# A change to a kernel

A Trainium2 kernel in raw Bass. Each change is traced through the code before it is run; then its result is given, and at the end why.

## The inputs

From the reference program:

~~~python
kernel_name = 'mk_gnn_ffn_d4_gnn_r32_854a38'
~~~

The reference program's inputs, by name, type and shape:

~~~text
x: float32 [3125, 256]
src: int32 [53125]
dst: int32 [53125]
edge_attr_2: float32 [53125, 2]
node_vec1: float32 [3125, 1]
L0_gnn_W1_l: float32 [256, 256]
L0_gnn_W1_r: float32 [256, 256]
L0_gnn_b1: float32 [256]
L0_gnn_W2_l: float32 [256, 256]
L0_gnn_W2_r: float32 [256, 256]
L0_gnn_b2: float32 [256]
L0_ffn_W_fx: float32 [256, 512]
L0_ffn_b_fx: float32 [512]
L0_ffn_W_x: float32 [256, 512]
L0_ffn_b_x: float32 [512]
L0_ffn_W_slice: float32 [64, 64]
L0_ffn_b_slice: float32 [64]
L0_ffn_W_q: float32 [64, 64]
L0_ffn_W_k: float32 [64, 64]
L0_ffn_W_v: float32 [64, 64]
L0_ffn_W_out: float32 [512, 256]
L0_ffn_b_out: float32 [256]
L0_ffn_temperature: float32 [1, 8, 1, 1]
L1_gnn_W1: float32 [256, 256]
L1_gnn_b1: float32 [256]
L1_gnn_W2: float32 [256, 256]
L1_gnn_b2: float32 [256]
L1_gnn_W3: float32 [256, 256]
L1_gnn_b3: float32 [256]
L1_ffn_gamma: float32 [256]
L1_ffn_beta: float32 [256]
L1_ffn_Wr: float32 [256, 8]
L1_ffn_br: float32 [8]
L1_ffn_W1: float32 [8, 256, 512]
L1_ffn_b1: float32 [8, 512]
L1_ffn_W2: float32 [8, 512, 256]
L1_ffn_b2: float32 [8, 256]
L2_gnn_W1: float32 [512, 256]
L2_gnn_b1: float32 [256]
L2_gnn_W2: float32 [1024, 256]
L2_gnn_b2: float32 [256]
L2_gnn_gamma: float32 [256]
L2_gnn_beta: float32 [256]
L2_ffn_Wr: float32 [256, 8]
L2_ffn_br: float32 [8]
L2_ffn_W1: float32 [8, 256, 512]
L2_ffn_b1: float32 [8, 512]
L2_ffn_W2: float32 [8, 512, 256]
L2_ffn_b2: float32 [8, 256]
L2_ffn_gamma: float32 [256]
L2_ffn_beta: float32 [256]
L3_gnn_w1_l: float32 [256, 256]
L3_gnn_w1_r: float32 [256, 256]
L3_gnn_b1: float32 [256]
L3_gnn_w2_l: float32 [256, 256]
L3_gnn_w2_r: float32 [256, 256]
L3_gnn_b2: float32 [256]
L3_ffn_Wr: float32 [256, 8]
L3_ffn_br: float32 [8]
L3_ffn_W1: float32 [8, 256, 256]
L3_ffn_b1: float32 [8, 256]
L3_ffn_g1: float32 [8, 256]
L3_ffn_be1: float32 [8, 256]
L3_ffn_m1: float32 [8, 256]
L3_ffn_v1: float32 [8, 256]
L3_ffn_W2: float32 [8, 256, 256]
L3_ffn_b2: float32 [8, 256]
L3_ffn_g2: float32 [8, 256]
L3_ffn_be2: float32 [8, 256]
L3_ffn_m2: float32 [8, 256]
L3_ffn_v2: float32 [8, 256]
L3_ffn_Wo: float32 [8, 256, 256]
L3_ffn_bo: float32 [8, 256]
~~~

## The kernel

This version passes the check below. Parts that the changes do not touch are left out, as marked.

~~~python
from contextlib import ExitStack, contextmanager
from math import ceil
import numpy as np
import concourse.bass as bass
from concourse import mybir
F32 = mybir.dt.float32
F32R = mybir.dt.float32r
F16 = mybir.dt.float16
BF16 = mybir.dt.bfloat16
I32 = mybir.dt.int32
U32 = mybir.dt.uint32
ALU = mybir.AluOpType
# ... lines 13 to 15 left out
ds = bass.ds
N = 3125
D = 256
P = 128
KD = D // P
# ... lines 21 to 23 left out
CH = 392
NCH = 8
NP = CH * NCH
# ... lines 27 to 30 left out
AW = NP + WIN // 2
# ... lines 32 to 36 left out
EG = 416
EU = 16
SLOTS = 8
AHEAD = 4
# ... lines 41 to 62 left out
class Machine:
    def __init__(self, nc, stack, ins, out):
# ... lines 65 to 69 left out
        self.degree = sb("degree", [P, AW])
        self.onehot = sb("onehot", [P, 1536])
# ... lines 72 to 83 left out
        self.count = sb("count", [P, P])
# ... lines 85 to 88 left out
        self.small = sb("small", [P, 320])
        self.banks = [stack.enter_context(nc.psum_tensor(f"bank{i}", [P, 512], F32)) for i in range(8)]
        self.fetched = [stack.enter_context(nc.semaphore(f"fetched{s}")) for s in range(EU)]
# ... lines 92 to 97 left out
        self.yT = self.sb("activations", [P, KD, NP])
        self.xT = self.sb("residual", [P, KD, NP])
    @contextmanager
    def room(self, words=BIG, split=0):
        with ExitStack() as stack:
# ... lines 103 to 106 left out
            else:
                self.gathered = stack.enter_context(self.nc.sbuf_tensor(f"gathered{self.rooms}", [P, SLOTS, D], F32))
# ... lines 109 to 123 left out
    def sums(self):
        return self.part(0, 6, AW)
    REG = 4 * AW
@contextmanager
def phase(m, *names):
# ... lines 129 to 131 left out
        block = stack.enter_context(m.nc.Block())
# ... lines 133 to 135 left out
                def _(eng):
                    eng.nop()
        @block.sync
        def _(sp):
            for s in stale:
                sp.sem_clear(s)
# ... lines 142 to 146 left out
        before, m.stale = m.stale, []
# ... lines 148 to 153 left out
class Steps:
    def __init__(self, eng, sem):
        self.eng, self.sem, self.n = eng, sem, 0
    def __call__(self, ins):
        ins.then_inc(self.sem, 1)
        self.n += 1
        self.eng.wait_ge(self.sem, self.n)
def tile_at(i, u, width, per):
    return ds(i * (width * per) + u * width, width)
def setup(m, lo, key):
# ... lines 164 to 174 left out
    with phase(m, "loaded", "pool_step", "dst_ready", "base_ready", "dve_step") as \
            (block, loaded, pool_step, dst_ready, base_ready, dve_step):
        @block.sync
        def _(sp):
            sp.dma_start(dst, ins["dst"]).then_inc(loaded, 16)
            sp.dma_start(m.src[:, :], ins["src"]).then_inc(loaded, 16)
            sp.dma_start(m.edge_w[:, 0:EG], ins["edge_w"]).then_inc(loaded, 16)
            sp.dma_start(m.vecs[:, :], ins["vecs"]).then_inc(loaded, 16)
            sp.wait_ge(loaded, 64)
# ... lines 184 to 206 left out
        def _(act):
            act.wait_ge(loaded, 64)
            act.wait_ge(pool_step, 1)
            nc.scalar.activation(m.edge_abs[:, :], m.edge_w[:, :], ACT.Abs)
        @block.vector
        def _(dve):
# ... lines 213 to 221 left out
            for bound, sign in ((TP - 0.5, 1.0), (-0.5, -1.0)):
                step(nc.vector.scalar_tensor_tensor(lo[:, 0:EG], key[:, 0:EG], -float(TP), src_f, ALU.mult, ALU.add))
                step(nc.vector.tensor_scalar(off, lo[:, 0:EG], bound, sign, ALU.is_gt if sign > 0 else ALU.is_lt,
                                             ALU.mult))
                step(nc.vector.tensor_tensor(key[:, 0:EG], key[:, 0:EG], off, ALU.add))
            step(nc.vector.scalar_tensor_tensor(lo[:, 0:EG], key[:, 0:EG], -float(TP), src_f, ALU.mult, ALU.add))
# ... lines 228 to 232 left out
                                                ALU.is_lt, ALU.mult))
            nc.vector.tensor_reduce(m.spans[:, 0:1], real, AX, ALU.max)
            step(nc.vector.tensor_scalar(base_f[0:1, :], neg_base[0:1, :], -1.0, None, ALU.mult))
            step(nc.vector.tensor_copy(m.base[:, :], base_f[0:1, :]))
def key_count(m):
    return m.onehot[:, 1200:1200 + KEYS // 2].bitcast(F16)
def build_counts(m, counts, lo, key, hot):
# ... lines 240 to 265 stand in the diff
                        s = b % 2 * AHEAD + k
                        last = nc.tensor.matmul(m.banks[s][:, 0:KEYS], src_hot[:, s, :], key_hot[:, s, :],
                                                start=True, stop=True)
# ... lines 269 to 285 stand in the diff
            dve.wait_ge(cleared, 2)
            dve.sem_inc(added, 2 * AHEAD)
            with dve.Fori(0, EG // EU) as i:
                for k in range(EU):
                    s, half = k % SLOTS, k // SLOTS
                    if s == 0:
                        dve.wait_ge(staged, i * 2 + half + 1)
# ... lines 293 to 307 stand in the diff
            (block, stored, ones_ready, multiplied, taken, spans_ready, dve_step):
        @block.sync
        def _(sp):
            for h in range(2):
                for t in range(0, NT, 5):
                    sp.dma_start(m.counts[h, t:t + 5].rearrange("t p n -> p t n"),
                                 counts[0:TP, t:t + 5, h * HALF:(h + 1) * HALF]).then_inc(stored, 16)
            sp.wait_ge(stored, 16 * 10)
        @block.tensor
        def _(pe):
            pe.wait_ge(ones_ready, 1)
            for c in range(NCH):
                for t in range(NT):
                    last = nc.tensor.matmul(m.banks[c][:, 0:CH], ones, counts[:, t, c * CH:(c + 1) * CH],
                                            start=t == 0, stop=t == NT - 1)
                last.then_inc(multiplied, 1)
        @block.gpsimd
        def _(pool):
            nc.gpsimd.memset(ones, 1.0).then_inc(ones_ready, 1)
            pool.wait_ge(taken, 1)
            nc.gpsimd.partition_all_reduce(m.spans[:, 1:2], m.spans[:, 0:1], P, RMAX).then_inc(spans_ready, 1)
        @block.vector
        def _(dve):
            step = Steps(dve, dve_step)
            for c in range(NCH):
# ... lines 333 to 335 left out
            nc.vector.tensor_reduce(m.spans[:, 2:3], degree, AX, ALU.max).then_inc(taken, 1)
# ... lines 337 to 346 left out
def general_sums(m, weighted=False):
    nc, ins = m.nc, m.ins
    nw = 3 if weighted else 1
    W = nw * DT
# ... lines 351 to 357 left out
    if not weighted:
        hi, lo, back = reg(W // 2).bitcast(BF16), reg(W // 2).bitcast(BF16), reg(W)
    with phase(m, "loaded", "dve_step") as (block, loaded, dve_step):
        @block.sync
        def _(sp):
            sp.dma_start(raw.bitcast(I32), ins["dst"]).then_inc(loaded, 16)
        @block.vector
        def _(dve):
            nc.vector.tensor_copy(src_f, m.src[:, :])
            dve.wait_ge(loaded, 16)
            nc.vector.tensor_copy(rel, raw.bitcast(I32))
    with nc.Fori(0, 2) as h, nc.Fori(0, NDT) as j:
        with phase(m) as (block,):
            @block.vector
            def _(dve):
                nc.vector.tensor_copy(src_rel, src_f)
                nc.vector.memset(acc, 0.0)
        with nc.Fori(0, NT) as t:
            with phase(m, "made", "multiplied", "dve_step", "acc_ready", "block_ready", "rows_loaded", "stored") as \
                    (block, made, multiplied, dve_step, acc_ready, block_ready, rows_loaded, stored):
                @block.sync
                def _(sp):
                    if weighted:
                        sp.dma_start(rows[0:TP, :], m.table[ds(t * TP, TP), :]).then_inc(rows_loaded, 16)
# ... lines 382 to 388 left out
                def _(pe):
                    bank = m.banks[0][:, 0:W]
                    nc.tensor.matmul(bank, m.zeros[:, 0:P], m.zeros[:, 0:W], start=True, stop=False)
                    with pe.Fori(0, EG // 2) as i:
                        for u in range(2):
                            pe.wait_ge(made, i * 2 + u + 1)
                            nc.tensor.matmul(bank, hot[:, u, 0:P], hot[:, u, P:], start=False, stop=False,
                                             skip_group_check=True).then_inc(multiplied, 1)
# ... lines 397 to 407 left out
                def _(dve):
                    dve.sem_inc(multiplied, 2)
                    with dve.Fori(0, EG // 2) as i:
                        for u in range(2):
# ... lines 412 to 418 left out
                            nc.vector.tensor_scalar(hot[:, u, P:P + DT], m.count[:, 0:DT], rel[:, c], None,
                                                    ALU.is_equal).then_inc(made, 1)
# ... lines 421 to 424 left out
                    if not weighted:
# ... lines 426 to 428 left out
                        nc.vector.tensor_tensor(lo, block_sums, back, ALU.subtract).then_inc(block_ready, 1)
# ... lines 430 to 452 left out
        def _(sp):
            with sp.Fori(0, NT // TU) as i:
                for u in range(TU):
                    sp.wait_ge(transposed, i * TU + u + 1)
                    sp.dma_start(stage[0:TP, u, :], rows[ds(i * (TU * TP) + u * TP, TP), :])\
                        .then_inc(row_loaded[u], 16)
        @block.gpsimd
        def _(pool):
            nc.gpsimd.memset(to[:, :, N:NP], 0.0)
# ... lines 462 to 473 left out
        def _(dve):
            dve.sem_inc(evacuated, TU)
            with dve.Fori(0, NT // TU) as i:
                for u in range(TU):
                    dve.wait_ge(transposed, i * TU + u + 1 + TU)
                    nc.vector.tensor_copy(to[:, :, tile_at(i, u, TP, TU)],
                                          m.banks[u][:, 0:KD * TP].rearrange("p (k n) -> p k n", k=KD))\
                        .then_inc(evacuated, 1)
def store_rows(m, of, rows):
    nc = m.nc
    cols = m.part(0, TU, KD, TP)
    tile = m.part(TU * KD * TP, TU, D)
    with phase(m, "staged", "transposed", *[f"row_stored{u}" for u in range(TU)], "evacuated") as \
            (block, staged, transposed, *row_stored, evacuated):
        @block.scalar
        def _(act):
            with act.Fori(0, NT // TU) as i:
                for u in range(TU):
                    act.wait_ge(transposed, i * TU + u + 1)
                    nc.scalar.copy(cols[:, u, :, :], of[:, :, tile_at(i, u, TP, TU)]).then_inc(staged, 1)
        @block.tensor
        def _(pe):
            pe.sem_inc(transposed, TU)
            with pe.Fori(0, NT // TU) as i:
                for u in range(TU):
                    pe.wait_ge(staged, i * TU + u + 1)
# ... lines 500 to 505 left out
        def _(dve):
            dve.sem_inc(evacuated, TU)
            with dve.Fori(0, NT // TU) as i:
                for u in range(TU):
                    dve.wait_ge(transposed, i * TU + u + 1 + TU)
                    dve.wait_ge(row_stored[u], i * 16 + 16)
                    nc.vector.tensor_copy(tile[0:TP, u, :], m.banks[u][0:TP, 0:D]).then_inc(evacuated, 1)
# ... lines 513 to 526 left out
def invert_degrees(m):
    nc = m.nc
    ROWS = NDT * 4
    small = m.small[0:ROWS, 0:3 * (NP // ROWS)].rearrange("p (j n) -> p j n", j=3)
    of, inverse, root = small[:, 0, :], small[:, 1, :], small[:, 2, :]
    with phase(m, "degrees_out", "loaded", "dve_step", "rooted", "computed", "stored") as \
            (block, degrees_out, loaded, dve_step, rooted, computed, stored):
        @block.sync
        def _(sp):
            sp.dma_start(m.inverses[0:1, :], m.degree[0:1, 0:NP]).then_inc(degrees_out, 16)
            sp.wait_ge(degrees_out, 16)
            sp.dma_start(of, m.inverses[0].rearrange("(p n) -> p n", p=ROWS)).then_inc(loaded, 16)
            sp.wait_ge(computed, 1)
            for j, v in ((INVERSE, inverse), (INVERSE_ROOT, root)):
                sp.dma_start(m.inverses[j].rearrange("(p n) -> p n", p=ROWS), v).then_inc(stored, 16)
            sp.wait_ge(stored, 32)
        @block.scalar
        def _(act):
            act.wait_ge(dve_step, 1)
            nc.scalar.activation(root, root, ACT.Sqrt).then_inc(rooted, 1)
        @block.vector
        def _(dve):
            step = Steps(dve, dve_step)
            dve.wait_ge(loaded, 16)
            step(nc.vector.tensor_scalar(root, of, 1.0, None, ALU.add))
            step(nc.vector.tensor_scalar(inverse, of, 1.0, None, ALU.max))
            step(nc.vector.reciprocal(inverse, inverse))
            dve.wait_ge(rooted, 1)
            nc.vector.reciprocal(root, root).then_inc(computed, 1)
def layer_norm(m, of, to, gamma=None, beta=None, add_to=None, row=None):
# ... lines 557 to 562 left out
    with phase(m, "mean_ready", "centred", "squared", "var_ready", "root_ready", "normed", "scaled", "dve_step",
# ... lines 564 to 567 left out
        def _(sp):
            if row is not None:
                sp.dma_start(degree_row(m), m.inverses[row].partition_broadcast(P)).then_inc(row_loaded, 16)
                sp.wait_ge(row_loaded, 16)
        @block.gpsimd
        def _(pool):
            with pool.Fori(0, NCH // LU) as i:
                for u in range(LU):
                    cols = tile_at(i, u, CH, LU)
                    pool.wait_ge(mean_ready, i * LU + u + 1)
                    pool.sem_inc(pool_claimed, 1)
                    nc.gpsimd.tensor_tensor(pair[:, u, :], of[:, 0, cols], of[:, 1, cols], ALU.add)\
                        .then_inc(paired, 1)
                for u in range(LU):
                    pool.wait_ge(squared, i * LU + u + 1)
                    pool.sem_inc(pool_claimed, 1)
# ... lines 584 to 615 left out
        def _(dve):
            dve.sem_inc(centred, LU)
            dve.sem_inc(normed, LU)
            with dve.Fori(0, NCH // LU) as i:
# ... lines 620 to 626 left out
                for u in range(LU):
                    cols = tile_at(i, u, CH, LU)
                    dve.wait_ge(root_ready, i * LU + u + 1 + LU)
                    nc.vector.reciprocal(root[:, u, :], root[:, u, :]).then_inc(dve_step, 1)
                    dve.wait_ge(dve_step, i * LU + u + 1)
# ... lines 632 to 645 left out
def turn_rows(m, of):
    nc = m.nc
    cols = m.part(0, TU, KD, TP)
    rows = row_tiles(m)
    with phase(m, "staged", "transposed", "evacuated") as (block, staged, transposed, evacuated):
        @block.scalar
        def _(act):
            with act.Fori(0, NT // TU) as i:
                for u in range(TU):
                    act.wait_ge(transposed, i * TU + u + 1)
                    nc.scalar.copy(cols[:, u, :, :], of[:, :, tile_at(i, u, TP, TU)]).then_inc(staged, 1)
# ... lines 657 to 668 left out
        def _(dve):
            dve.sem_inc(evacuated, TU)
            with dve.Fori(0, NT // TU) as i:
                for u in range(TU):
                    dve.wait_ge(transposed, i * TU + u + 1 + TU)
                    nc.vector.tensor_copy(one_tile(rows, i, u), m.banks[u][0:TP, 0:D]).then_inc(evacuated, 1)
# ... lines 675 to 680 left out
def count_product(m, counts, first, with_self=False):
    nc = m.nc
    sums = m.sums
# ... lines 684 to 693 left out
        def _(sp):
            for h in range(2):
                with sp.Fori(0, NT // TU) as i:
                    for u in range(TU):
                        sp.wait_ge(act_ready, h * NT + i * TU + u + 1)
                        sp.wait_ge(dve_ready, h * NT + i * TU + u + 1)
                        sp.dma_start(stream[0:TP, u, :], counts[h][ds(i * TU + u, 1)].rearrange("a p n -> p (a n)"))\
                            .then_inc(counts_loaded[u], 16)
# ... lines 702 to 770 left out
def weighted_sums(m):
# ... lines 772 to 774 left out
    W = 3 * WIN
# ... lines 776 to 780 left out
    with phase(m, "staged", "made", "multiplied", "added", "cleared", "slot_claimed", "edges_staged", "half_claimed") as \
            (block, staged, made, multiplied, added, cleared, slot_claimed, edges_staged, half_claimed):
        @block.scalar
        def _(act):
            nc.scalar.copy(m.part(4 * AW, 32, AW // 8), repeat_first(m.zeros[:, :], 32)).then_inc(cleared, 1)
            with act.Fori(0, EG // EU) as i:
                for h in range(2):
                    act.wait_ge(made, i * EU + h * SLOTS + 1)
                    nc.scalar.copy(m.base_cols[:, h, :], m.base[:, ds(i * EU + h * SLOTS, SLOTS)])
                    for j, of in enumerate((m.dst_rel, m.edge_abs, m.edge_w)):
                        last = nc.scalar.copy(edge_cols[:, h, j, :], of[:, ds(i * EU + (h + 1) * SLOTS, SLOTS)])
                    last.then_inc(edges_staged, 1)
        @block.gpsimd
        def _(pool):
            with pool.Fori(0, EG // EU) as i:
                for k in range(EU):
                    s = k % SLOTS
                    if s == 0:
                        pool.wait_ge(multiplied, i * (EU // AHEAD) + (k - SLOTS) // AHEAD + DONE)
                        pool.sem_inc(slot_claimed, 1)
                        nc.gpsimd.tensor_copy(m.src_cols[:, k // SLOTS, :], m.src[:, ds(i * EU + k, SLOTS)])\
                            .then_inc(staged, 1)
                        pool.wait_ge(staged, i * 2 + k // SLOTS + 1)
# ... lines 804 to 809 left out
        def _(pe):
            pe.sem_inc(multiplied, DONE)
            with pe.Fori(0, EG // EU) as i:
                for k in range(EU):
                    s = k % SLOTS
                    if k % AHEAD == 0:
                        pe.wait_ge(made, i * EU + k + AHEAD)
                        pe.wait_ge(added, i * EU + k + AHEAD)
# ... lines 818 to 827 left out
        def _(dve):
            def make(o, rel, size, weight):
# ... lines 830 to 832 left out
                nc.vector.tensor_scalar(hot[:, o, 1, :], m.count[:, 0:WIN], rel, size,
                                        ALU.is_equal, ALU.mult).then_inc(made, 1)
            for k in range(SLOTS):
                make(k, *(of[:, k:k + 1] for of in (m.dst_rel, m.edge_abs, m.edge_w)))
            nc.vector.memset(all_sums[:, 0:4, :], 0.0).then_inc(cleared, 1)
            dve.wait_ge(cleared, 2)
            dve.sem_inc(added, SLOTS)
            with dve.Fori(0, EG // EU) as i:
                for k in range(EU):
                    s, half = k % SLOTS, k // SLOTS
                    if s == 0:
                        dve.wait_ge(edges_staged, i * 2 + half + 1)
                        dve.sem_inc(half_claimed, 1)
                    at = dve.value_load(m.base_cols[0:1, half, s:s + 1], min_val=0, max_val=N - 1)
                    if k % AHEAD == 0:
                        dve.wait_ge(multiplied, i * (EU // AHEAD) + k // AHEAD + 1 + DONE)
                    dve.wait_ge(added, i * EU + k + SLOTS)
                    view = all_sums[:, :, ds(at, WIN)]
                    nc.vector.tensor_tensor(view, view, product(k).rearrange(
                        "p (w n) -> p w n", w=8), ALU.add).then_inc(added, 1)
                    make(s, *(edge_cols[:, half, j, s:s + 1] for j in range(3)))
def sage_update(m, w_l, w_r, b, last_layer):
# ... lines 855 to 858 left out
    sums = m.sums
# ... lines 860 to 862 left out
        def _(sp):
            for j, name in enumerate((w_l, w_r)):
                sp.dma_start(w[:, j, :, :], ins[name].rearrange("(k p) o -> p k o", p=P)).then_inc(loaded, 16)
# ... lines 866 to 921 left out
def repeat_last(ap, n):
    return ap.unsqueeze(2).broadcast_to([*ap.shape, n])
def repeat_first(ap, n):
    return ap.unsqueeze(1).broadcast_to([ap.shape[0], n, ap.shape[1]])
def slice_attention(m):
# ... lines 927 to 932 left out
    HP = HG // P
# ... lines 934 to 963 left out
    with phase(m, "cleared", "loaded", "multiplied", "dve_step") as (block, cleared, loaded, multiplied, dve_step):
        @block.gpsimd
        def _(pool):
            nc.gpsimd.memset(attn, 0.0)
            nc.gpsimd.memset(tok, 0.0)
            nc.gpsimd.memset(wT[:, :, N:NP], 0.0)
            nc.gpsimd.memset(pair, 0.0).then_inc(cleared, 1)
        @block.sync
        def _(sp):
# ... lines 973 to 980 left out
            sp.wait_ge(cleared, 1)
# ... lines 982 to 986 left out
        def _(pe):
            pe.wait_ge(loaded, 16 * 14)
            for j in range(HP):
                for k in range(KD):
                    nc.tensor.matmul(m.banks[k][:, j * P:(j + 1) * P], wx_t[:, j, k * P:(k + 1) * P], pair[:, 0, :],
                                     start=True, stop=True)
                last = nc.tensor.matmul(m.banks[2][0:1, j * P:(j + 1) * P], m.vec("L0_ffn_b_x", j), pair[:, 0, :],
                                        start=True, stop=True)
            last.then_inc(multiplied, 1)
# ... lines 996 to 1009 left out
    LOGITS, ROWS, TURNED, NORM, MIXED = (0, 1), 2, (3, 4), 5, (6, 7)
    with phase(m, "staged", "y_turned", "y_taken", "logits_ready", "centred", "exped", "normed", "mixed_in",
# ... lines 1012 to 1015 left out
        def _(act):
            act.sem_inc(y_taken, 1)
            act.sem_inc(w_taken, 2)
            def front(i, u):
                act.wait_ge(mixed_in, i * TU + u + 1)
                nc.scalar.copy(y_cols[:, u, :, :], m.yT[:, :, tile_at(i, u, TP, TU)]).then_inc(staged, 1)
                act.wait_ge(y_turned, i * TU + u + 1)
                nc.scalar.copy(y_rows[0:TP, u, :], m.banks[ROWS][0:TP, 0:D]).then_inc(y_taken, 1)
# ... lines 1024 to 1041 left out
        def _(pe):
# ... lines 1043 to 1046 left out
            def front(i, u):
                pe.wait_ge(staged, i * TU + u + 1)
# ... lines 1049 to 1058 left out
            def back(i, u):
# ... lines 1060 to 1067 left out
                for j in range(HP):
# ... lines 1069 to 1071 left out
                    last = nc.tensor.matmul(m.banks[NORM][:, j:j + 1], w, m.ones[0:TP, 0:1], start=False, stop=False,
                                            skip_group_check=True)
# ... lines 1074 to 1084 left out
        def _(dve):
            heads = lambda ap: ap.rearrange("p (h g) -> p h g", h=HEADS)
            def centre(i, u):
# ... lines 1088 to 1092 left out
                nc.vector.tensor_tensor(heads(probs[0:TP, u, :]), logits, repeat_last(top[0:TP, u, :], G),
                                        ALU.subtract).then_inc(centred, 1)
            def norm(i, u):
                p = heads(probs[0:TP, u, :])
                dve.wait_ge(exped, i * TU + u + 1)
                nc.vector.tensor_reduce(tot[0:TP, u, :], p, AX, ALU.add).then_inc(summed, 1)
                dve.wait_ge(summed, i * TU + u + 1)
                nc.vector.reciprocal(tot[0:TP, u, :], tot[0:TP, u, :]).then_inc(inverted, 1)
                dve.wait_ge(inverted, i * TU + u + 1)
                nc.vector.tensor_tensor(p, p, repeat_last(tot[0:TP, u, :], G), ALU.mult).then_inc(normed, 1)
            dve.sem_inc(centred, 1)
# ... lines 1104 to 1112 stand in the diff
            pe.wait_ge(taken, 1)
            for j in range(HP):
                for k in range(KD):
                    nc.tensor.transpose(m.banks[k][:, j * P:(j + 1) * P], mixed[:, j, k * P:(k + 1) * P], m.ident[:, :])
                last = nc.tensor.transpose(m.banks[2][0:1, j * P:(j + 1) * P], mixed[:, j, D:D + 1], m.ident[:, :])
            last.then_inc(multiplied, 1)
            pe.wait_ge(taken, 2)
# ... lines 1120 to 1153 left out
        def _(act):
            act.wait_ge(exped, 1)
            nc.scalar.activation(score, score, ACT.Exp).then_inc(exped, 1)
        @block.vector
        def _(dve):
            step = Steps(dve, dve_step)
            norm, inv = tiny[:, 0:HP], tiny[:, HP:2 * HP]
# ... lines 1161 to 1185 left out
            nc.vector.tensor_tensor(score, score, repeat_last(tiny[:, 8:8 + HP], G), ALU.subtract).then_inc(exped, 1)
# ... lines 1187 to 1204 left out
        def _(pe):
            with pe.Fori(0, NCH // 2) as i:
                for u in range(2):
                    pe.wait_ge(taken, i * 2 + u + 1)
                    for f in range(KD):
                        for j in range(HP):
                            last = nc.tensor.matmul(m.banks[2 * u + f][:, 0:CH], mo[:, j, f * P:(f + 1) * P],
                                                    wT[:, j, tile_at(i, u, CH, 2)], start=j == 0, stop=j == HP - 1)
                    last.then_inc(multiplied, 1)
# ... lines 1214 to 1232 left out
        def _(dve):
            for k in range(KD):
                nc.vector.tensor_tensor(m.yT[:, k, :], m.yT[:, k, :], inv_root, ALU.mult)
# ... lines 1236 to 1241 left out
            def _(sp):
                sp.dma_start(w, ins[f"L1_gnn_W{layer}"].rearrange("(k p) o -> p k o", p=P)).then_inc(loaded, 16)
# ... lines 1244 to 1290 left out
def gates(m, w_r, b_r, top_two):
# ... lines 1292 to 1307 left out
        def _(sp):
            sp.dma_start(wr, ins[w_r].rearrange("(k p) e -> p k e", p=P)).then_inc(loaded, 16)
            sp.dma_start(br, ins[b_r]).then_inc(loaded, 16)
        @block.gpsimd
        def _(pool):
            order_i = rows(NE).bitcast(I32)
            nc.gpsimd.memset(gate[:, N:NP], 0.0)
            nc.gpsimd.iota(order_i, [[-1, NE]], base=NE, channel_multiplier=0).then_inc(ordered, 1)
            pool.wait_ge(ordered, 1)
            nc.gpsimd.tensor_copy(order, order_i)
        @block.tensor
        def _(pe):
            pe.wait_ge(loaded, 32)
            with pe.Fori(0, NCH // 2) as i:
                for u in range(2):
                    pe.wait_ge(logits_taken, i * 2 + u + 1)
                    for k in range(KD):
                        last = nc.tensor.matmul(m.banks[u][0:NE, 0:CH], wr[:, k, :], m.yT[:, k, tile_at(i, u, CH, 2)],
                                                start=k == 0, stop=k == KD - 1)
                    last.then_inc(multiplied, 1)
        @block.vector
        def _(dve):
            dve.wait_ge(loaded, 32)
            dve.sem_inc(logits_taken, 2)
            with dve.Fori(0, NCH // 2) as i:
                for u in range(2):
                    dve.wait_ge(multiplied, i * 2 + u + 1)
                    nc.vector.tensor_scalar(logit[:, tile_at(i, u, CH, 2)], m.banks[u][0:NE, 0:CH], br, None,
                                            ALU.add).then_inc(logits_taken, 1)
    def turn(of, to, back):
        with phase(m, "staged", "transposed", "taken", "bank_claimed") as (block, staged, transposed, taken, bank_claimed):
            @block.scalar
            def _(act):
                with act.Fori(0, NT // TU) as i:
                    for u in range(TU):
                        act.wait_ge(transposed, i * TU + u + 1)
                        if back:
                            nc.scalar.copy(stage[0:TP, u, 0:NE], of[:, ds(i * TU + u, 1), :]
                                           .rearrange("p a e -> p (a e)")).then_inc(staged, 1)
                        else:
                            nc.scalar.copy(stage[0:NE, u, :], of[:, tile_at(i, u, TP, TU)]).then_inc(staged, 1)
            @block.tensor
            def _(pe):
                pe.sem_inc(transposed, TU)
                with pe.Fori(0, NT // TU) as i:
                    for u in range(TU):
                        pe.wait_ge(staged, i * TU + u + 1)
# ... lines 1355 to 1375 left out
        def _(act):
            act.wait_ge(centred, 1)
            v = b if top_two else W
            nc.scalar.activation(v, v, ACT.Exp).then_inc(exped, 1)
# ... lines 1380 to 1411 left out
        def _(sp):
            sp.dma_start(m.gate_rows, gate).then_inc(stored, 16)
            sp.wait_ge(stored, 16)
# ... lines 1415 to 1421 left out
def experts(m, layers, activate, per_feature, out_bias):
# ... lines 1423 to 1447 left out
    banks, first_bank = [], 0
# ... lines 1449 to 1454 left out
        for step in range(ITEMS + L - 1):
# ... lines 1456 to 1461 left out
    with phase(m, *names, "y_high", "y_low", "scalars_staged", "out_taken", "weighed_ready", "raw_loaded", "raw_used", "raw_high", "weights_ready",
# ... lines 1463 to 1467 left out
        def _(sp):
            def load_weights(e):
                to = 0
                for l in layers:
                    sp.dma_start(raw[:, to:to + l.words].rearrange("p (k o) -> p k o", k=l.K),
                                 ins[l.name][ds(e, 1)].rearrange("e (k p) o -> p (e k) o", p=P)).then_inc(raw_loaded, 16)
                    to += l.words
            def turn(i, last):
                for u in range(2):
                    for c in range(NCH):
                        sp.wait_ge(out_taken, i * ITEMS + u * NCH + c + 1)
# ... lines 1479 to 1489 left out
        def _(pool):
            with pool.Fori(0, NE // 2) as i:
                for u in range(2):
                    pool.wait_ge(raw_loaded, (i * 2 + u + 1) * (16 * L))
                    pool.wait_ge(ready[-1], i * ITEMS + u * NCH + NCH)
# ... lines 1495 to 1532 left out
        def _(act):
            for s in range(L - 1):
                act.sem_inc(activated[s], layers[s].H)
            for k in range(KD):
                nc.scalar.copy(y[:, 0, k, :], m.yT[:, k, :]).then_inc(y_high, 1)
            act.wait_ge(y_low, KD)
            with act.Fori(0, NE // 2) as i:
                for s, l in enumerate(layers[:-1]):
                    act.wait_ge(activated[s], i * (ITEMS * l.H) + l.H)
                    for to, of in zip(scalars[s], per_feature[s]):
                        nc.scalar.copy(to, of[:, ds(i * (2 * l.H), 2 * l.H)]).then_inc(scalars_staged, 1)
                act.wait_ge(scalars_staged, i * staged_per_turn + staged_per_turn)
                for s, n in steps():
# ... lines 1546 to 1556 left out
                    nc.scalar.copy(hidden[s][:, n % 2, 0, :], whole[s]).then_inc(high[s], 1)
        @block.vector
        def _(dve):
# ... lines 1560 to 1566 left out
            with dve.Fori(0, NE // 2) as i:
                for s, n in steps():
# ... lines 1569 to 1576 left out
                    dve.wait_ge(gate_loaded[c % 2], (i * NCH + n // 2 + 1) * 16)
                    dve.wait_ge(out_taken, g + 2)
                    for f in range(KD):
                        last = nc.vector.scalar_tensor_tensor(
                            weighed[:, f, :], banks[s][n % 2][f][:, 0:CH],
                            m.vec(out_bias)[:, ds(i * (2 * KD) + u * KD + f, 1)], gate[:, c % 2, :], ALU.add, ALU.mult)
# ... lines 1583 to 1591 left out
def directional(m):
    nc, ins = m.nc, m.ins
    store_rows(m, m.yT, m.table)
# ... lines 1595 to 1597 left out
        weighted_sums(m)
    sums = m.sums
    wsum = m.part(6 * AW, 2, AW)
    w1 = m.part(8 * AW, 2 * KD, D)
    w2 = m.part(8 * AW + 2 * KD * D, 4 * KD, D)
    own = m.gathered[:, 0:4, :].rearrange("p a b -> p (a b)")[:, 0:KD * CH].rearrange("p (f n) -> p f n", f=KD)
    snorm = m.gathered[:, 4:8, :].rearrange("p a b -> p (a b)")[:, 0:2 * CH].rearrange("p (u n) -> p u n", u=2)
# ... lines 1605 to 1613 stand in the diff
            sp.dma_start(w2, ins["L2_gnn_W2"].rearrange("(k p) o -> p k o", p=P)).then_inc(loaded, 16)
            with sp.Fori(0, NCH // 2) as i:
                for u in range(2):
                    sp.wait_ge(out_taken, i * 2 + u + 1)
                    sp.dma_start(snorm[:, u, :], ins["snorm"][ds(i * 2 * CH + u * CH, CH)].partition_broadcast(P))\
                        .then_inc((snorm_loaded0, snorm_loaded1)[u], 16)
        @block.tensor
        def _(pe):
# ... lines 1622 to 1646 stand in the diff
                cols = ds(c * CH, CH)
                act.wait_ge(edge_products, c + 1)
                act.wait_ge(joined, c + 1)
                for f in range(KD):
                    last = nc.scalar.activation(own[:, f, :], m.banks[OWN[f]][:, 0:CH], ACT.Identity,
                                                bias=m.vec("L2_gnn_b1", f))
                last.then_inc(own_taken, 1)
                act.wait_ge(joined, c + 2)
                for f in range(KD):
                    v = sums[:, 4 + f, cols]
# ... lines 1657 to 1659 left out
        def _(dve):
            PER = 6
            dve.sem_inc(out_taken, 2)
            dve.sem_inc(joined, 1)
            with dve.Fori(0, NCH // 2) as i:
                for u in range(2):
                    c = i * 2 + u
                    cols = ds(i * 2 * CH + u * CH, CH)
                    n = [0]
                    def step(ins_):
                        ins_.then_inc(dve_step, 1)
                        n[0] += 1
                        dve.wait_ge(dve_step, c * PER + n[0])
                    totals = (m.degree[:, cols], wsum[:, 0, cols], wsum[:, 1, cols])
                    nc.vector.tensor_scalar(inv[:, 0, :], totals[0], 1.0, None, ALU.max)
# ... lines 1675 to 1686 stand in the diff
                    step(last)
                    for f in range(KD):
                        for w in range(3):
                            v = sums[:, 2 * w + f, cols]
                            last = nc.vector.tensor_tensor(v, v, inv[:, min(w, 1), :], ALU.mult)
                    step(last)
                    for f in range(KD):
                        v = sums[:, 4 + f, cols]
                        last = nc.vector.tensor_tensor(v, v, m.yT[:, f, cols], ALU.subtract)
                    last.then_inc(joined, 1)
                    dve.wait_ge(multiplied, c + 1)
                    for f in range(KD):
                        last = nc.vector.tensor_scalar(sums[:, f, cols], m.banks[OWN[f]][:, 0:CH], m.vec("L2_gnn_b2", f),
# ... lines 1700 to 1702 left out
                    for f in range(KD):
                        last = nc.vector.tensor_tensor(sums[:, f, cols], sums[:, f, cols], snorm[:, u, :], ALU.mult)
                    last.then_inc(out_taken, 1)
                    assert n[0] == PER
    stat = m.small
    sq = m.part(2 * AW, KD, NP)
    with phase(m, "centred", "squared", "rooted", "scaled_ready", "relu_done", "dve_step") as \
            (block, centred, squared, rooted, scaled_ready, relu_done, dve_step):
# ... lines 1711 to 1741 left out
def experts_for_all(m):
    nc, ins = m.nc, m.ins
    HT = H1 // P
    CAP = float(ceil(N * 1.25 / NE))
    w1 = m.part(m.REG, 2, KD * H1).rearrange("p e (k h) -> p e k h", k=KD)
    w2 = m.part(m.REG + 2048, 2, HT * D).rearrange("p e (h o) -> p e h o", h=HT)
# ... lines 1748 to 1759 left out
    with phase(m, "loaded", "ordered", "averaged", "multiplied", "centred", "exped", "dve_step", "chosen_ready",
# ... lines 1761 to 1764 left out
        def _(sp):
            sp.dma_start(wr, ins["L2_ffn_Wr"].rearrange("(k p) e -> p k e", p=P)).then_inc(loaded, 16)
            sp.dma_start(br, ins["L2_ffn_br"]).then_inc(loaded, 16)
            for j in range(2):
# ... lines 1769 to 1771 left out
                sp.dma_start(w1[:, j, :, :], one_of("L2_ffn_W1").rearrange("e (k p) h -> p (e k) h", p=P)).then_inc(w_loaded, 16)
                sp.dma_start(w2[:, j, :, :], one_of("L2_ffn_W2").rearrange("e (h p) o -> p (e h) o", p=P)).then_inc(w_loaded, 16)
# ... lines 1774 to 1777 left out
        def _(pool):
            nc.gpsimd.iota(order_i, [[-1, NE]], base=NE, channel_multiplier=0).then_inc(ordered, 1)
            pool.wait_ge(ordered, 1)
            nc.gpsimd.tensor_copy(order, order_i).then_inc(ordered, 1)
# ... lines 1782 to 1793 left out
        def _(act):
            for n, v in enumerate((weight, weight, one(3))):
                act.wait_ge(centred, n + 1)
                nc.scalar.activation(v, v, ACT.Exp).then_inc(exped, 1)
# ... lines 1798 to 1845 left out
    with phase(m, "hidden_ready", "gelu_done", "consumed", "added") as \
            (block, hidden_ready, gelu_done, consumed, added):
        @block.tensor
        def _(pe):
            with pe.Fori(0, NCH) as c:
# ... lines 1851 to 1869 left out
                pe.wait_ge(added, c + 1)
# ... lines 1871 to 1883 left out
        def _(dve):
            dve.sem_inc(consumed, 2 * HT)
            dve.sem_inc(added, 1)
            with dve.Fori(0, NCH) as c:
# ... lines 1888 to 1892 left out
                last.then_inc(added, 1)
# ... lines 1894 to 1900 left out
        def _(act):
            for l, n in enumerate("12"):
                last = nc.scalar.activation(scale[:, l, :], m.vec("L3_ffn_v" + n), ACT.Sqrt, bias=m.eps[:, 1:2])
            last.then_inc(rooted, 1)
# ... lines 1905 to 1919 left out
def program(nc, ins, out, stop=8):
    with ExitStack() as stack:
        m = Machine(nc, stack, ins, out)
        with nc.sbuf_tensor("source_tiles", [P, 2, EG + 2 * AHEAD], F32) as tiles:
            lo, key = tiles[:, 0, :], tiles[:, 1, :]
# ... lines 1925 to 1927 left out
                    nc.sbuf_tensor("edge_one_hots", [P, 2 * AHEAD * (P + KEYS)], BF16) as hot:
# ... lines 1929 to 2001 left out
~~~

## The check

Each version is built for the chip and then run in the instruction-level simulator with its race detector on. The run must end, and the outputs must be finite and agree with the reference within bounds. A version can fail by a data race, a semaphore race, a deadlock, NaN or inf, wrong values, a read of memory that it has not written, or a refusal by the build. The simulator fills memory that was never written with NaN and refuses most reads of bytes that still belong to an earlier tile. The race detector takes semaphore waits and drains, with what follows from them, as order. Queue order serves between TensorE's matmuls and transposes, except in the row-tile case below; on another engine it does not order a compute instruction's write after an earlier compute instruction's read, whatever the distance. It also counts as data races, when nothing orders them, two engines on one PSUM bank and 32-partition quadrant, reads included; two matmuls from different row tiles of one tiling mode into one bank and quadrant; and two Pool instructions in which different Q7 cores both read or both write the same 16 partitions, the cores being counted from each operand's start partition. A wait on an engine's compute instruction covers its earlier compute instructions. Most reads of SBUF or PSUM bytes last written under another tensor's name are refused, padding included.

## Change 1, to the kernel above

~~~diff
--- before.py
+++ after.py
@@ -240,26 +240,44 @@
     nc = m.nc
     src_hot = hot[:, 0:2 * AHEAD * P].rearrange("p (s n) -> p s n", s=2 * AHEAD)
     key_hot = hot[:, 2 * AHEAD * P:].rearrange("p (s n) -> p s n", s=2 * AHEAD)
-    lo_h, count_h = m.onehot[:, 0:(EG + 2 * AHEAD) // 2].bitcast(F16), m.onehot[:, 600:600 + P // 2].bitcast(F16)
+    MADE = EU // AHEAD
+    lo_cols = m.small[:, 2 * SLOTS:4 * SLOTS].rearrange("p (h n) -> p h n", h=2)
     key_cols = m.small[:, 0:2 * SLOTS].rearrange("p (h n) -> p h n", h=2)
-    with phase(m, "src_made", "key_made", "multiplied", "added", "cleared", "dve_step", "staged",
-               "half_claimed") as \
-            (block, src_made, key_made, multiplied, added, cleared, dve_step, staged, half_claimed):
+    with phase(m, "src_made", "key_made", "multiplied", "added", "cleared", "staged",
+               "half_claimed", "lo_staged", "pool_claimed") as \
+            (block, src_made, key_made, multiplied, added, cleared, staged, half_claimed,
+             lo_staged, pool_claimed):
         @block.gpsimd
         def _(pool):
             nc.gpsimd.memset(counts[:, NT // 2:, :], 0.0).then_inc(cleared, 1)
+            with pool.Fori(0, EG // EU) as i:
+                for k in range(EU):
+                    s = k % SLOTS
+                    if s == 0:
+                        pool.wait_ge(lo_staged, i * 2 + k // SLOTS + 1)
+                    if k % AHEAD == 0:
+                        pool.wait_ge(multiplied, i * (EU // AHEAD) + k // AHEAD - 1 + MADE)
+                        pool.sem_inc(pool_claimed, 1)
+                    last = nc.gpsimd.tensor_scalar(src_hot[:, s, :], m.count[:, :], lo_cols[:, k // SLOTS, s:s + 1], None,
+                                                   ALU.is_equal)
+                    if k % AHEAD == AHEAD - 1:
+                        last.then_inc(src_made, 1)
         @block.scalar
         def _(act):
+            act.sem_inc(src_made, MADE)
             with act.Fori(0, EG // EU) as i:
                 for h in range(2):
+                    act.wait_ge(src_made, i * (EU // AHEAD) + (h + 1) * (SLOTS // AHEAD))
+                    nc.scalar.copy(lo_cols[:, h, :], lo[:, ds(i * EU + h * SLOTS, SLOTS)]).then_inc(lo_staged, 1)
                     act.wait_ge(key_made, i * EU + h * SLOTS + 1)
                     nc.scalar.copy(m.base_cols[:, h, :], m.base[:, ds(i * EU + h * SLOTS, SLOTS)])
                     nc.scalar.copy(key_cols[:, h, :], key[:, ds(i * EU + (h + 1) * SLOTS, SLOTS)]).then_inc(staged, 1)
         @block.tensor
         def _(pe):
+            pe.sem_inc(multiplied, MADE)
             with pe.Fori(0, EG // EU) as i:
                 for b in range(EU // AHEAD):
-                    pe.wait_ge(src_made, i * (EU // AHEAD) + b + 1)
+                    pe.wait_ge(src_made, i * (EU // AHEAD) + b + 1 + MADE)
                     pe.wait_ge(key_made, i * EU + (b + 1) * AHEAD)
                     pe.wait_ge(added, i * EU + (b + 1) * AHEAD)
                     for k in range(AHEAD):
@@ -269,17 +287,9 @@
                     last.then_inc(multiplied, 1)
         @block.vector
         def _(dve):
-            step = Steps(dve, dve_step)
-            def make_src(o, c):
-                nc.vector.tensor_tensor(src_hot[:, o:o + AHEAD, :], repeat_first(count_h, AHEAD),
-                                        repeat_last(lo_h[:, ds(c, AHEAD)], P), ALU.is_equal).then_inc(src_made, 1)
             def make_key(o, of):
                 nc.vector.tensor_scalar(key_hot[:, o, :], key_count(m), of, None, ALU.is_equal)\
                     .then_inc(key_made, 1)
-            nc.vector.tensor_copy(count_h, m.count[:, :])
-            step(nc.vector.tensor_copy(lo_h, lo[:, 0:EG + 2 * AHEAD]))
-            for b in range(2):
-                make_src(b * AHEAD, b * AHEAD)
             for k in range(2 * AHEAD):
                 make_key(k, key[:, k:k + 1])
             nc.vector.memset(counts[:, 0:NT // 2, :], 0.0).then_inc(cleared, 1)
@@ -293,15 +303,12 @@
                         dve.sem_inc(half_claimed, 1)
                     at = dve.value_load(m.base_cols[0:1, half, s:s + 1], min_val=0, max_val=N - 1)
                     if k % AHEAD == 0:
-                        dve.wait_ge(multiplied, i * (EU // AHEAD) + k // AHEAD + 1)
+                        dve.wait_ge(multiplied, i * (EU // AHEAD) + k // AHEAD + 1 + MADE)
                     dve.wait_ge(added, i * EU + k + 2 * AHEAD)
                     view = counts[:, :, ds(at, WIN)]
                     nc.vector.tensor_tensor(view, view, m.banks[s][:, 0:KEYS].rearrange("p (t n) -> p t n", t=NT),
                                             ALU.add).then_inc(added, 1)
                     make_key(s, key_cols[:, half, s:s + 1])
-                    if k % AHEAD == AHEAD - 1:
-                        b = k // AHEAD
-                        make_src(b % 2 * AHEAD, i * EU + (b + 2) * AHEAD)
     ones = m.onehot[:, 0:P // 2].bitcast(BF16)
     degree = m.degree[:, 0:NP]
     with phase(m, "stored", "ones_ready", "multiplied", "taken", "spans_ready", "dve_step") as \
@@ -1104,9 +1111,9 @@
             with dve.Fori(0, NT // TU) as i:
                 centre(i, 0)
                 for u in range(TU):
+                    norm(i, u)
                     if u + 1 < TU:
                         centre(i, u + 1)
-                    norm(i, u)
     with phase(m, "multiplied", "taken", "dve_step", "exped") as (block, multiplied, taken, dve_step, exped):
         @block.tensor
         def _(pe):
@@ -1605,9 +1612,18 @@
     inv = m.onehot[:, 0:3 * CH].rearrange("p (w n) -> p w n", w=3)
     OWN = (6, 7)
     with phase(m, "loaded", "snorm_loaded0", "snorm_loaded1", "edge_products", "own_taken", "joined", "absolute", "multiplied", "out_taken",
-               "dve_step") as \
+               "dve_step", "pool_claimed", "pool_weighed") as \
             (block, loaded, snorm_loaded0, snorm_loaded1, edge_products, own_taken, joined, absolute, multiplied, out_taken,
-             dve_step):
+             dve_step, pool_claimed, pool_weighed):
+        @block.gpsimd
+        def _(pool):
+            with pool.Fori(0, NCH) as c:
+                cols = ds(c * CH, CH)
+                pool.wait_ge(own_taken, c + 1)
+                pool.sem_inc(pool_claimed, 1)
+                for w, total in enumerate((m.degree[:, cols], wsum[:, 0, cols], wsum[:, 1, cols])):
+                    last = nc.gpsimd.tensor_tensor(sums[:, 2 * w + 1, cols], own[:, 1, :], total, ALU.mult)
+                last.then_inc(pool_weighed, 1)
         @block.sync
         def _(sp):
             sp.dma_start(w1, ins["L2_gnn_W1"].rearrange("(k p) o -> p k o", p=P)).then_inc(loaded, 16)
@@ -1622,25 +1638,29 @@
             pe.wait_ge(loaded, 32)
             with pe.Fori(0, NCH) as c:
                 cols = ds(c * CH, CH)
+                pe.wait_ge(joined, c + 1)
+                for w in range(3):
+                    for f in range(KD):
+                        for k in range(KD):
+                            nc.tensor.matmul(m.banks[2 * w + f][:, 0:CH], w1[:, k, f * P:(f + 1) * P],
+                                             sums[:, 2 * w + k, cols], start=k == 0, stop=k == KD - 1)
                 pe.wait_ge(out_taken, c + 2)
                 for f in range(KD):
                     for k in range(KD):
-                        nc.tensor.matmul(m.banks[OWN[f]][:, 0:CH], w1[:, KD + k, f * P:(f + 1) * P], m.yT[:, k, cols],
-                                         start=k == 0, stop=k == KD - 1)
-                for w in range(3):
-                    for f in range(KD):
-                        for k in range(KD):
-                            last = nc.tensor.matmul(m.banks[2 * w + f][:, 0:CH], w1[:, k, f * P:(f + 1) * P],
-                                                    sums[:, 2 * w + k, cols], start=k == 0, stop=k == KD - 1)
+                        last = nc.tensor.matmul(m.banks[OWN[f]][:, 0:CH], w1[:, KD + k, f * P:(f + 1) * P],
+                                                m.yT[:, k, cols], start=k == 0, stop=k == KD - 1)
                 last.then_inc(edge_products, 1)
                 pe.wait_ge(own_taken, c + 1)
+                def join(blocks):
+                    for f in range(KD):
+                        for k in blocks:
+                            rhs = m.yT[:, k, cols] if k < KD else sums[:, k - KD, cols]
+                            last = nc.tensor.matmul(m.banks[OWN[f]][:, 0:CH], w2[:, k, f * P:(f + 1) * P], rhs,
+                                                    start=k == 0, stop=k == 4 * KD - 1, skip_group_check=True)
+                    return last
+                join(range(KD))
                 pe.wait_ge(absolute, c + 1)
-                for f in range(KD):
-                    for k in range(4 * KD):
-                        rhs = m.yT[:, k, cols] if k < KD else sums[:, k - KD, cols]
-                        last = nc.tensor.matmul(m.banks[OWN[f]][:, 0:CH], w2[:, k, f * P:(f + 1) * P], rhs,
-                                                start=k == 0, stop=k == 4 * KD - 1)
-                last.then_inc(multiplied, 1)
+                join(range(KD, 4 * KD)).then_inc(multiplied, 1)
         @block.scalar
         def _(act):
             with act.Fori(0, NCH) as c:
@@ -1675,12 +1695,12 @@
                     step(nc.vector.tensor_scalar(inv[:, 1, :], totals[1], 1e-8, None, ALU.add))
                     step(nc.vector.reciprocal(inv[:, 0:2, :], inv[:, 0:2, :]))
                     dve.wait_ge(own_taken, c + 1)
-                    for f in range(KD):
-                        for w in range(3):
-                            v = sums[:, 2 * w + f, cols]
-                            last = nc.vector.tensor_tensor(v, own[:, f, :], totals[w], ALU.mult)
+                    for w in range(3):
+                        last = nc.vector.tensor_tensor(sums[:, 2 * w, cols], own[:, 0, :], totals[w], ALU.mult)
                     step(last)
                     for f in range(KD):
+                        if f:
+                            dve.wait_ge(pool_weighed, c + 1)
                         for w in range(3):
                             v = sums[:, 2 * w + f, cols]
                             last = nc.vector.tensor_tensor(v, v, m.banks[2 * w + f][:, 0:CH], ALU.add)
~~~

### Trace

1. Hunks in order.
 - build_counts setup: `lo_h`/`count_h` in `m.onehot` go; `lo_cols = m.small[:, 16:32]` and `MADE = 4` come; `dve_step` goes; `lo_staged`, `pool_claimed` come.
 - build_counts Pool and ACT: Pool now makes `src_hot` one slot at a time; ACT stages `lo` columns and pre-increments `src_made` by 4.
 - build_counts PE and DVE: PE pre-increments `multiplied` by 4; the waits on `src_made` (PE) and `multiplied` (DVE) move by 4; `make_src` and its two copies go.
 - slice_attention: `norm(i, u)` now precedes `centre(i, u + 1)`.
 - directional: Pool makes the odd rows of `sums`; PE does edge products before the OWN banks 6 and 7 and splits the join; DVE makes only the even rows.

2. Are the operands of `nc.gpsimd.tensor_scalar(src_hot[:, s, :], m.count[:, :], lo_cols[...], None, ALU.is_equal)` legal and written? All lie in SBUF, so the Trainium skill's ban on GpSimd touching PSUM is not met. `m.count` was read by the removed DVE copy in this same phase, so it is ready at entry. `lo_cols` has 16 columns inside the 320 of `m.small`, next to `key_cols` at 0:16, without overlap. ACT writes it in this phase under the same name. The last `lo` read is 25*16+8 to 416, inside EG. The result is 0 or 1 in the same BF16 buffer, so values are unchanged.

3. Does Pool overwrite a `src_hot` slot still read by PE? With g = i*4 + k//4, Pool waits for `multiplied` >= g+3.
 - g=0 wants 3 and g=1 wants 4, both given by `pe.sem_inc(multiplied, MADE)`; the slots are fresh.
 - g=2 wants 5: group 0, which used slots 0-3, is finished.
 - g=50 wants 53: 49 groups finished, that is 0 to 48, and 48 is the last user of its slots.
 - g=103 wants 106: 102 groups, 0 to 101.

 Matmuls complete in program order, so the increment on the fourth covers the other three. This is exact.

4. Does PE read too early? It waits for `src_made` >= g+1+4. The 4 comes from ACT and g+1 from Pool groups, each carried by the fourth `tensor_scalar`, which covers its earlier ones. Can Pool's increments and ACT's pre-increment be confused? Pool's first group follows `lo_staged` >= 1, which comes from a copy that ACT issues after `act.sem_inc(src_made, MADE)`. The 4 is therefore always there first, and each value has one meaning.

5. Is `lo_cols` overwritten early? ACT at (i,h) waits for i*4 + 2(h+1). (0,0) wants 2 and (0,1) wants 4, met by its own 4. (1,0) wants 6: Pool groups 0 and 1, all readers of half 0. (1,1) wants 8: groups 2 and 3 as well. (25,1) wants 104: 100 groups, through iteration 24. Pool reads half h after `lo_staged` >= 2i+h+1, so data are fresh.

6. Can the new ring deadlock?
 - ACT (0,0) copies `lo`; `key_made` >= 1 comes from the eight initial keys; `staged` becomes 1.
 - Pool runs its memset, then groups 0 and 1. PE group 0 has `src_made` 5, `key_made` 4 and `added` 4 of the initial 8.
 - DVE wants `multiplied` 5, adds, and makes key 9. ACT (0,1) staged its `lo` half before waiting for that 9, then copies the key half.
 - Pool group 2 wants `lo_staged` 2 and `multiplied` 5, both reachable.
 - ACT (1,0) wants `src_made` 6, then `key_made` 17, the first make of DVE half 1. That make needs PE group 2, hence Pool group 2, both behind ACT (0,1) only.

 The pattern repeats by 4 groups and no edge points backwards.

7. What hung on the removed block? `step` and `dve_step` served only `lo_h`, `count_h` and `make_src`. The first remaining DVE instructions read `key` and `key_count(m)`, made before this phase and not touched by the removed copies. DVE's wait is g+1+4, meaning group g finished, which agrees with PE's pre-increment. Bank reuse through `added` is unchanged.

8. Attention reorder: does `norm(i, u)` need `centre(i, u + 1)`? `norm` waits for `exped` of tile u, whose input is `centred` of tile u, already issued. `summed` and `inverted` are separate semaphores carrying the same counts. The `tot` and `probs` slots are per u, so moving tile 1's centre after tile 0's norm touches other bytes. A cycle would need ACT or PE to require tile u+1 centred before tile u is exponentiated. Those ACT and PE lines are partly left out; the printed lines show no such edge.

9. directional, PE banks 0-5: iteration c waits for `joined` >= c+1. c=0 is met by DVE's 1. c=1 wants 2: DVE's iteration 0 subtract, after its adds that read banks 0-5. c=7 wants 8, seven iterations finished. The later `out_taken` >= c+2 still guards banks 6 and 7: c=1 wants 3, that is DVE iteration 0's last multiply, after its OWN reads. `edge_products` now rides on the OWN matmuls, issued last, and in-order completion covers the edge matmuls.

10. Split join: `join(range(KD))` follows `own_taken` >= c+1, so ACT has read banks 6 and 7. Each bank gets start at k=0, then k=1, then after `absolute` k=2..7 with stop at 7. The Trainium skill says `first_mm` clears only its own 2 KiB bank, so bank 7's start leaves bank 6's partial sum alone. Nobody printed reads these banks before `multiplied`. The early half reads only `yT` and `w2`, so it needs nothing from `absolute`.

11. Pool in directional: it writes `sums[:, 1/3/5, cols]` after `own_taken` >= c+1, which follows ACT's wait on `edge_products`, so PE's reads of the old rows are finished. DVE writes rows 0, 2, 4, disjoint. DVE's f=1 adds wait for `pool_weighed` >= c+1; the f=0 adds touch only rows covered by `step(last)`. Can ACT overwrite `own` under Pool? ACT at c+1 waits for `joined` >= c+2, incremented after DVE waited for `pool_weighed` >= c+1. That closes it. The three Pool instructions start at partition 0 on every operand, so each core keeps its own partitions. `wsum` at 6*AW lies beyond `sums`.

12. Does DVE's `PER = 6` still hold? The change keeps one `step(last)` after the multiplies and one after the adds, so the assertion is unaffected. Deadlock here: Pool needs only ACT's `own_taken`; PE's edge products at c+1 need `joined` from DVE c, which needs Pool c, and none needs PE c+1.

13. No fault was found. The riskiest new access is Pool's read of `own[:, 1, :]` against ACT's next write, closed by `dve.wait_ge(pool_weighed, c + 1)` ahead of `joined`. The largest doubt left is the unprinted ACT and PE order in slice_attention. The forecast is a pass.

Verdict before the run: it passes the check (chance of passing: 85 in 100).

### Result

The version passed the check.

## Why change 1 passed

A near version failed with a data race:

~~~text
RaceCondition: Single-core race (core 0)
WRITE(edge_one_hots) without proper synchronization with prior op WRITE(edge_one_hots) which is Pool instruction #25, but this WRITE is only synchronized with Pool instructions through #22.
Prior Instruction I-167 :  PL TensorScalarPtr out=[dt.bfloat16@edge_one_hots_set:[[4224, 128], [1, 128]]] in=[dt.float32@count_set:[[128, 128], [1, 128]], dt.float32@small_set+16:[[320, 128], [1, 1]]] op0=AluOpType.is_equal reverse0=False op1=AluOpType.bypass reverse1=False apply_transpose=False is_tensor_scalar_addr=False is_scalar_tensor_tensor=False is_tensor_tensor_scan=False negate_second_output=False 
[cut]
~~~

From that version to this one:

~~~diff
--- before.py
+++ after.py
@@ -257,5 +257,5 @@
                         pool.wait_ge(lo_staged, i * 2 + k // SLOTS + 1)
                     if k % AHEAD == 0:
-                        pool.wait_ge(multiplied, i * (EU // AHEAD) + k // AHEAD - 2 + MADE)
+                        pool.wait_ge(multiplied, i * (EU // AHEAD) + k // AHEAD - 1 + MADE)
                         pool.sem_inc(pool_claimed, 1)
                     last = nc.gpsimd.tensor_scalar(src_hot[:, s, :], m.count[:, :], lo_cols[:, k // SLOTS, s:s + 1], None,
@@ -1112,7 +1112,7 @@
                 centre(i, 0)
                 for u in range(TU):
+                    norm(i, u)
                     if u + 1 < TU:
                         centre(i, u + 1)
-                    norm(i, u)
     with phase(m, "multiplied", "taken", "dve_step", "exped") as (block, multiplied, taken, dve_step, exped):
         @block.tensor
~~~

The easiest place to break is Pool's reuse of a `src_hot` slot. Group g rewrites the four slots of group g-2, so it needs PE to have finished g-2. `pool.wait_ge(multiplied, i * (EU // AHEAD) + k // AHEAD - 1 + MADE)` asks for g+3. Less the 4 of `pe.sem_inc(multiplied, MADE)`, that is g-1 groups, 0 to g-2. PE multiplied g-2 only after its wait on `src_made`, so the same wait also orders Pool's new write after its old write.

The near version had `- 2`: g+2, so groups 0 to g-3 only. `lo_staged` does not help. For even g, ACT's copy behind it waited for `src_made` at g+2, which is again g-2 Pool groups, 0 to g-3.

The message fits. The prior write is a Pool `is_equal` with `small_set+16`, column 0 of `lo_cols`, and an `edge_one_hots` output without an offset, slot 0. The later write reached order only through #22, while the prior one is #25. The later instruction is cut; it is likely Pool's write of slot 0 two groups on. On that reading, Pool's queue alone did not order the two writes. By the code, PE's read of that slot was unguarded too, though the message does not name it.

On a chip. No chip run of this version is shown, and a pass in the simulator leaves that open.

The trace in hindsight. The forecast was right. Step 3 decided it: it counts g=2 as 5, g=50 as 53 and g=103 as 106, all correct. It asks only about PE's reads; the message names two writes, the earlier one Pool's and the later one, by the code, likely Pool's too, which the same wait orders through PE's `src_made` wait. Step 13 ranks the read of `own[:, 1, :]` as riskiest, while the near version broke at the slot wait. Step 7's claim about when `key_count(m)` was written and step 8's about ACT and PE order rest on left-out lines; the pass settles both for the simulator only.

To carry over. When an engine takes over filling a ring of slots, count its reuse wait, pre-increment subtracted, against the group that last held the slots: it must cover that group's reader and, through it, the engine's own earlier write.
